# A change to a kernel

A Trainium2 kernel in raw Bass for eight cores. Each change is traced through the code before it is run; then its result is given, and at the end why.

## The inputs

From the reference program:

~~~python
kernel_name = 'mk_conv_preact_d2_conv_nchw384_r4_d43596'
_drawn_inputs = setup_inputs
def setup_inputs(seed: int=0):
    np.random.seed(seed)
    _w = jnp.asarray
    def _rec_inputs():
        import jax
        import jax.numpy as jnp
        _gk = jax.random.key(seed)
        x = -0.0001538 + 1 * jax.random.normal(jax.random.fold_in(_gk, 1), (16, 96, 32, 32), jnp.float32)
        return x
    x = _rec_inputs()
    def _L0_conv_setup():
        import jax, jax.numpy as jnp
        import numpy as np
        B, C, H, W = (16, 96, 32, 32)
        NUM_HEADS = 8
        HEAD_DIM = C // NUM_HEADS
        SCALE = HEAD_DIM ** (-0.5)
        key = jax.random.key(seed)
        k0, k1, k2, k3 = jax.random.split(key, 4)
        s = 0.02
        return {'x': jax.random.normal(k0, (B, C, H, W), dtype=jnp.float32), 'w_qkv': jax.random.normal(k1, (3 * C, C), dtype=jnp.float32) * s, 'w_proj': jax.random.normal(k2, (C, C), dtype=jnp.float32) * s, 'b_proj': jax.random.normal(k3, (C,), dtype=jnp.float32) * s}
    _L0_conv_all = _L0_conv_setup()
    _L0_conv_in = {k: v for k, v in _L0_conv_all.items() if k in ('w_qkv', 'w_proj', 'b_proj')}
    del _L0_conv_all
    def _L1_conv_setup():
        import jax, jax.numpy as jnp
        import numpy as np
        B, C, H, W = (32, 96, 28, 28)
        E, HID, K = (4, 96, 2)
        key = jax.random.key(seed)
        ks = jax.random.split(key, 5)
        x = jax.random.normal(ks[0], (B, C, H, W), jnp.float32)
        gate_w = jax.random.normal(ks[1], (C, E), jnp.float32) * 0.02
        gate_b = jnp.zeros((E,), jnp.float32)
        w1 = jax.random.normal(ks[2], (E, HID, C), jnp.float32) * 0.02
        b1 = jnp.zeros((E, HID), jnp.float32)
        w2 = jax.random.normal(ks[3], (E, C, HID), jnp.float32) * 0.02
        b2 = jnp.zeros((E, C), jnp.float32)
        return {'x': x, 'gate_w': gate_w, 'gate_b': gate_b, 'w1': w1, 'b1': b1, 'w2': w2, 'b2': b2}
    _L1_conv_all = _L1_conv_setup()
    _L1_conv_in = {k: v for k, v in _L1_conv_all.items() if k in ('gate_w', 'gate_b', 'w1', 'b1', 'w2', 'b2')}
    del _L1_conv_all
    return {'x': x, 'L0_conv_w_qkv': _L0_conv_in['w_qkv'], 'L0_conv_w_proj': _L0_conv_in['w_proj'], 'L0_conv_b_proj': _L0_conv_in['b_proj'], 'L1_conv_gate_w': _L1_conv_in['gate_w'], 'L1_conv_gate_b': _L1_conv_in['gate_b'], 'L1_conv_w1': _L1_conv_in['w1'], 'L1_conv_b1': _L1_conv_in['b1'], 'L1_conv_w2': _L1_conv_in['w2'], 'L1_conv_b2': _L1_conv_in['b2']}
def setup_inputs(seed=0):
    import zlib
    import numpy as np
    out = dict(_drawn_inputs(seed))
    spreads = {'L1_conv_gate_b': (0.0, 0.8), 'L1_conv_b1': (0.0, 0.324), 'L1_conv_b2': (0.0, 0.1)}
    factors = {'L0_conv_w_qkv': 8.0,
     'L0_conv_w_proj': 8.0,
     'L0_conv_b_proj': 3.049,
     'L1_conv_gate_w': 8.0}
    for name, (base, spread) in spreads.items():
        noise = np.random.default_rng([zlib.crc32(name.encode()), seed]).standard_normal(out[name].shape)
        drawn = base * np.exp(spread * noise) if base else spread * noise
        out[name] = jnp.asarray(drawn.astype(out[name].dtype))
    for name, factor in factors.items():
        out[name] = (out[name] * factor).astype(out[name].dtype)
    return out
~~~

## The kernel

This version passes the check below. Parts that the changes do not touch are left out, as marked.

~~~python
import struct
from contextlib import ExitStack
import concourse.bass as bass
from concourse import mybir
ALU = mybir.AluOpType
ACT = mybir.ActivationFunctionType
AX = mybir.AxisListType
F32 = mybir.dt.float32
BF16 = mybir.dt.bfloat16
I32 = mybir.dt.int32
CORES = 8
B, C, H, W = 16, 96, 32, 32
OWN = B // CORES
OTHERS = B - OWN
PASSES = OTHERS // OWN
N = H * W
NH, D = 8, 12
HG = 4
UNITS = NH // HG
GROUP = D * HG
SCALE = float(D) ** -0.5
P = 128
HALF = 512
HALVES = N // HALF
KT = N // P
QT = HALF // P
PARTS = 3
PAIRS = PARTS * PARTS * D
ROWS = PAIRS + PARTS
ONES0 = 96
VW = 32
LW = VW // UNITS
DW = NH * HALF // P
E, HID, K = 4, 96, 2
BLK = E * HID // P
SHARE = P // E
TWO_ONES = struct.unpack("f", struct.pack("I", 0x3F803F80))[0]
GRP = 3
# ... lines 39 to 44 stand in the diff
ALL = OWN * STEPS
UNIT = KT
NUNITS = ALL // UNIT
# ... lines 48 to 60 stand in the diff
def steps_end(m):
# ... lines 62 to 80 stand in the diff
NORM = STATS + 2
GATE = ALL + 1
# ... lines 83 to 87 left out
Y_BANKS = (MXB, MXB + 1, MXB + 2, ACC, MXB)
# ... lines 89 to 91 left out
def redo(b, what, half=None):
    return REDO * b + what if half is None else REDO * b + REDO_HALF + 6 * half + what
def misc_jobs(mixing):
    at = {}
    def put(slot, *job):
        at.setdefault(slot, []).append(job)
    for r in range(OWN):
        put(FIRST_MEANS + 2 * r, "mean", r)
        put(FIRST_MEANS + 2 * r + 1, "dev", r)
# ... lines 101 to 108 stand in the diff
    put(NORM + 2, "dev", OWN)
    put(GATE, "gate", 0)
    if mixing:
        for i, slot in enumerate(HIDDEN_SLOTS):
# ... lines 113 to 122 left out
        for half in range(HALVES):
# ... lines 124 to 127 left out
def wait(eng, sem, value):
    if value > 0:
        eng.wait_ge(sem, value)
def search_place(t, i):
    _, tile, tiles, first = MAXIMA[share(t)]
    h, r = divmod(HG * (t - first) + i, tiles * HALVES)
    return h, tile + r // HALVES, r % HALVES
def attention_mixture_kernel(nc, x, x_rest, wqk, wv, wp, gw, gb, w1, b1, w2, b2, b2_tiles, ident, gavg, spread_den,
                             one_row, expert_rows, out):
    with ExitStack() as ctx:
        def sb(name, shape, dt=F32):
            return ctx.enter_context(nc.sbuf_tensor(name, shape, dt))
        def fixed(name):
            return ctx.enter_context(nc.semaphore(name))
        pass_sems = []
        def sem(name):
            pass_sems.append(fixed(name))
            return pass_sems[-1]
        ps = ctx.enter_context(nc.psum_tensor("ps", [P, 8, HALF], F32))
        X = sb("X", [C, OWN, N])
        xn = sb("xn", [C, OWN, N])
        Qs = sb("Qs", [P, OWN, HALVES, UNITS, HG, HALF], BF16)
        Ks = sb("Ks", [P, OWN, UNITS, HG, N], BF16)
        V = [sb(f"V{i}", [P, KT, NH, VW]) for i in range(OWN)]
        qkf = sb("qkf", [C, 2, N])
        rest = qkf[:].rearrange("c w (i n) -> c (w i) n", n=HALF)
        parts_all = sb("parts_all", [P, 2, PARTS, N], BF16)
        parts = parts_all[0:C]
        probs = sb("probs", [P, 2, HG, HALF])
        acc_sb = [sb(f"acc_sb{i}", [P, HALF]) for i in range(HALVES)]
        den = [sb(f"den{i}", [P, HALF]) for i in range(HALVES)]
        lc = [sb(f"lc{i}", [P, DW]) for i in range(HALVES)]
# ... lines 160 to 165 stand in the diff
        mts = sb("mts", [MR, P])
        mparts = sb("mparts", [MR, PARTS, P], BF16)
        identity = sb("identity", [P, P])
        gavg_sb = sb("gavg_sb", [C, C])
        wqk_sb = sb("wqk_sb", [C, 2, C])
# ... lines 171 to 181 left out
        ones = sb("ones", [P, P])
        warm = sb("warm", [P, P + HALF], BF16)
        tables = sb("tables", [P, 2])
# ... lines 185 to 187 left out
        dev, var, sd, nt, sc, bi = (sb(n, [C, ROUNDS]) for n in ("dev", "var", "sd", "nt", "sc", "bi"))
# ... lines 189 to 192 left out
        scale = sb("scale", [P, OWN, KT])
# ... lines 194 to 206 left out
        coef = [sb(f"coef{k}", [P, E, KT]) for k in range(K)]
# ... lines 208 to 219 stand in the diff
        arrived = fixed("arrived")
        go = {n: fixed(f"go_{n}") for n in ("pe", "act", "dve", "pool")}
        queued, shifted = fixed("queued"), sem("shifted")
        saved, more_in, redone, stored_again = fixed("saved"), fixed("more_in"), fixed("redone"), fixed("stored_again")
        x_in = [[sem(f"x_in{b}{i}") for i in range(HALVES)] for b in range(OWN)]
        chain_v, chain_p = sem("chain_v"), sem("chain_p")
# ... lines 226 to 239 stand in the diff
        mparts_ready = sem("mparts_ready")
        mrow_in = [sem(f"mrow_in{i}") for i in range(2)]
        st_ready, exp_done, pv_done, acc_out = sem("st_ready"), sem("exp_done"), sem("pv_done"), sem("acc_out")
        lc_in, rl_ready, r_out, l_in = sem("lc_in"), sem("rl_ready"), sem("r_out"), sem("l_in")
        den_ready, on_ready = sem("den_ready"), sem("on_ready")
        first_spread, first_spread_out = sem("first_spread"), sem("first_spread_out")
        h_xn, e_in, e_out = sem("h_xn"), sem("e_in"), sem("e_out")
        scale_ready, cnt_in = sem("scale_ready"), sem("cnt_in")
        hid_ready, hid_out = sem("hid_ready"), sem("hid_out")
# ... lines 249 to 293 stand in the diff
                for k in range(PARTS):
                    sp.wait_ge(mparts_ready, PARTS * m + k + 1)
                    sp.dma_start(Qs[PAIRS + k:PAIRS + k + 1, b, half, g, :, tile * P:(tile + tiles) * P],
                                 mparts[0:HG * tiles, k, :]).then_inc(mrow_in[m % 2], 16)
            def collect_den(hh):
                half = hh % HALVES
                sp.wait_ge(acc_out, hh + 1)
                sp.dma_start(lc[half][:], acc_sb[half][D:P:LW, :]).then_inc(lc_in, 16)
            def spread_den_rows(hh):
                half = hh % HALVES
                sp.wait_ge(rl_ready, hh + 1)
                sp.dma_start(r_dram[half].rearrange("h (c w) -> (h c) w", w=DW), lc[half][:]).then_inc(r_out, 16)
# ... lines 306 to 341 stand in the diff
                todo[3 * UNIT + 1] = [(load_image_parts, 1)]
                for slot in sorted(todo):
# ... lines 344 to 378 stand in the diff
            run_pass()
            results = [(b, i, slice(i * HALF, (i + 1) * HALF)) for b in range(OWN) for i in range(HALVES)]
# ... lines 381 to 415 left out
        def _(pe):
            def run_pass(mixing):
                jobs, number = misc_jobs(mixing)
                def turn(*job):
# ... lines 420 to 426 stand in the diff
                def dev_(r):
                    pe.wait_ge(gn_in, 2 * r + 2)
                    turn("dev", r)
                    pe.matmul(ps[0:C, MISC, 0:1], gavg_sb[:], dev[:, r:r + 1],
                              start=True, stop=True).then_inc(misc_ready, 1)
# ... lines 432 to 442 stand in the diff
                    turn("v", b, i)
                    n = KT // 2
                    for k in range(n):
                        kt = i * n + k
                        mm = pe.matmul(ps[:, MISC, k * C:(k + 1) * C], xn[:, b, kt * P:(kt + 1) * P], wv_sb[:],
                                       start=True, stop=True)
                    mm.then_inc(misc_ready, 1)
# ... lines 450 to 457 stand in the diff
                    pe.wait_ge(negm_ready, m + 1)
                    turn("max", m)
                    pe.transpose(ps[0:rows, MISC, 0:P], negm[m % 2][:, 0:rows], identity[:]).then_inc(misc_ready, 1)
# ... lines 461 to 532 left out
                def do_jobs(slot):
                    for job in jobs.get(slot, ()):
                        does[job[0]](*job[1:])
                def score_t(a, j):
                    m = share(a)
                    u, tile, tiles, first = MAXIMA[m]
                    b, half, g = unit(u)
                    queries = tiles * P
# ... lines 541 to 546 stand in the diff
                        pe.wait_ge(exp_done, score + 1)
                    elif searched is not None:
                        pe.wait_ge(max_done, searched + 1)
                    for n in range(QT // tiles):
                        kt = (a - first) * (QT // tiles) + n
                        mm = pe.matmul(ps[:, bank, n * queries:(n + 1) * queries],
                                       Ks[0:ROWS, b, g, j, kt * P:(kt + 1) * P],
                                       Qs[0:ROWS, b, half, g, j, tile * P:tile * P + queries], start=True, stop=True)
                    mm.then_inc(st_ready, 1)
                def score_m(t, i):
# ... lines 557 to 568 stand in the diff
                              start=True, stop=True).then_inc(mx_ready, 1)
                def prob_v(a, part):
                    u, tile, tiles, first = MAXIMA[share(a)]
# ... lines 572 to 574 left out
                    todo = {1: (0,), 2: (1,), 3: (2, 3)}[part] if several == QT else (0,) if part == (2 if a < LATE // HG else 3) else ()
# ... lines 576 to 584 left out
                    for n in todo:
                        kt = (a - first) * several + n
                        for j in range(HG):
                            mm = pe.matmul(ps[VW * j:VW * (j + 1), ACC, tile * P:tile * P + queries],
                                           V[b][:, kt, HG * g + j, :], probs[:, a % 2, j, n * queries:(n + 1) * queries],
# ... lines 590 to 611 stand in the diff
                    for j in range(HG):
                        if a is not None:
# ... lines 614 to 616 left out
                        if a and j:
# ... lines 618 to 625 stand in the diff
                done, spreads = 0, 0
# ... lines 627 to 691 left out
        def _(act):
            def run_pass(mixing):
# ... lines 694 to 699 left out
                def v(b, i):
# ... lines 701 to 704 left out
                    src = ps[:, MISC, 0:n * C].rearrange("p (k h d) -> p k h d", k=n, d=D)
                    for g in range(UNITS):
                        heads = slice(HG * g, HG * (g + 1))
                        ins = nc.scalar.copy(V[b][:, i * n:(i + 1) * n, heads, LW * g:LW * g + D], src[:, :, heads, :])
                    ins.then_inc(misc_out, 1)
# ... lines 710 to 718 stand in the diff
                    left("max", m)
                    wait(act, mparts_ready, PARTS * m)
                    nc.scalar.copy(mts[0:rows], ps[0:rows, MISC, 0:P]).then_inc(misc_out, 1)
                def turn_(b):
                    left("turn", b)
                    nc.scalar.copy(scale_t[:, b], ps[0:KT, MISC, 0:P]).then_inc(misc_out, 1)
# ... lines 725 to 728 left out
                def do_jobs(slot):
                    for job in jobs.get(slot, ()):
                        if job[0] in does:
                            does[job[0]](*job[1:])
# ... lines 733 to 738 left out
                def copy_acc(hh):
                    act.wait_ge(pv_done, HSTEPS * (hh + 1))
                    wait(act, on_ready, hh - 1)
                    nc.scalar.copy(acc_sb[hh % HALVES][:], ps[:, ACC, :]).then_inc(acc_out, 1)
                deviation(0)
                def first_mid_part(i):
# ... lines 745 to 769 stand in the diff
                        if j == 2:
# ... lines 771 to 778 stand in the diff
                        weight_exp(0)
# ... lines 780 to 786 left out
                if mixing:
# ... lines 788 to 796 left out
                    for slot in range(SLOTS + 5, SLOTS + 8):
# ... lines 798 to 803 stand in the diff
            act.wait_ge(flags_ready, 1)
# ... lines 805 to 822 left out
        def _(dve):
            def over_e(v):
                return v.unsqueeze(2).broadcast_to([P, KT, E])
            def run_pass(mixing):
# ... lines 827 to 862 left out
                def seed(r):
# ... lines 864 to 867 left out
                    nc.vector.tensor_scalar(sc[:, it].bitcast(I32), sc[:, it].bitcast(I32), -1, GUESS,
                                            ALU.mult, ALU.add).then_inc(newton_in, 1)
                def normalise(r, half):
                    cols = slice(half * HALF, (half + 1) * HALF)
                    return nc.vector.tensor_scalar(xn[:, r % OWN, cols], X[:, r % OWN, cols], sc[:, r:r + 1],
                                                   bi[:, r:r + 1], ALU.mult, ALU.add)
# ... lines 874 to 888 stand in the diff
                    left("proj", hh)
                    nc.vector.tensor_tensor(X[:, b, cols], ps[0:C, MISC, :], X[:, b, cols], ALU.add).then_inc(misc_out, 1)
# ... lines 891 to 972 left out
                def do_jobs(slot):
                    for job in jobs.get(slot, ()):
                        if job[0] in does:
                            does[job[0]](*job[1:])
# ... lines 977 to 982 left out
                image_stats(0)
# ... lines 984 to 1012 stand in the diff
                                negm[m % 2][:, 0:HG * tiles].rearrange("p (h t) -> p h t", h=HG),
                                hm[u % 2][:, :, tile:tile + tiles, :], AX.X, ALU.max, negate=True).then_inc(negm_ready, 1)
# ... lines 1015 to 1101 left out
        def _(pool):
            def run_pass(mixing):
# ... lines 1104 to 1131 left out
                def split_max(m):
                    rows = HG * MAXIMA[m][2]
                    pool.wait_ge(misc_out, number["max", m] + 1)
                    if m:
                        pool.wait_ge(mrow_in[(m - 1) % 2], 16 * PARTS * ((m - 1) // 2 + 1))
                    split([mparts[0:rows, i, :] for i in range(PARTS)], mts[0:rows], max_parts)
                def split_qk(which):
# ... lines 1139 to 1149 stand in the diff
                    pool.wait_ge(l_in, 16 * (hh + 1))
                    if hh >= HALVES:
                        pool.wait_ge(misc_ready, number["proj", hh - HALVES] + 1)
                    nc.gpsimd.tensor_tensor(on[half][:], acc_sb[half][:], den[half][:], ALU.mult).then_inc(on_ready, 1)
                todo = {}
                for m in range(len(MAXIMA)):
# ... lines 1156 to 1165 stand in the diff
                todo[UNIT + 2] = [(split_qk, 0)]
# ... lines 1167 to 1170 left out
                if mixing:
                    for half in range(HALVES):
                        cols = slice(half * HALF, (half + 1) * HALF)
                        pool.wait_ge(y_out, half + 1)
# ... lines 1175 to 1180 stand in the diff
                for g in range(UNITS):
                    ins = nc.gpsimd.memset(V[i][:, :, HG * g:HG * (g + 1), LW * g + D:LW * g + D + 1], 1.0)
                ins.then_inc(set_up, 1)
            nc.gpsimd.memset(ones[:], 1.0).then_inc(set_up, 1)
# ... lines 1185 to 1202 left out
    wqk = np.stack([w[i].reshape(UNITS, HG, D, C).transpose(3, 0, 2, 1).reshape(C, C) for i in range(2)], axis=1)
# ... lines 1204 to 1241 left out
~~~

## The check

Each version is built for the chip and then run in the instruction-level simulator with its race detector on. The run must end, and the outputs must be finite and agree with the reference within bounds. A version can fail by a data race, a semaphore race, a deadlock, NaN or inf, wrong values, a read of memory that it has not written, or a refusal by the build. The simulator fills memory that was never written with NaN and refuses most reads of bytes that still belong to an earlier tile. The race detector takes semaphore waits and drains, with what follows from them, as order. Queue order serves between TensorE's matmuls and transposes, except in the row-tile case below; on another engine it does not order a compute instruction's write after an earlier compute instruction's read, whatever the distance. It also counts as data races, when nothing orders them, two engines on one PSUM bank and 32-partition quadrant, reads included; two matmuls from different row tiles of one tiling mode into one bank and quadrant; and two Pool instructions in which different Q7 cores both read or both write the same 16 partitions, the cores being counted from each operand's start partition. A wait on an engine's compute instruction covers its earlier compute instructions. Most reads of SBUF or PSUM bytes last written under another tensor's name are refused, padding included.

## Change 1, to the kernel above

~~~diff
--- before.py
+++ after.py
@@ -39,6 +39,7 @@
 EPS = 1e-5
 DURING_SEARCH = OWN
 GUESS = 0x5F3759DF
+LEAST = -3.0e38
 NEWTON_STEPS = 3
 ROUNDS = 2 * OWN
 STEPS = KT * UNITS * HALVES
@@ -48,13 +49,14 @@
 HSTEPS = UNITS * KT
 LEAD = 11
 SLOTS = ALL + LEAD
-START = 5
-FIRST_SHARES = (1,) * QT
-MAXIMA = tuple((0, sum(FIRST_SHARES[:i]), n, sum(FIRST_SHARES[:i]) * UNIT // QT)
-               for i, n in enumerate(FIRST_SHARES)) + tuple((u, 0, QT, UNIT * u) for u in range(1, NUNITS))
+SHARED = HG * QT
+MAXIMA = tuple((u, 0, QT, UNIT * u) for u in range(NUNITS))
 SC, MXB, ACC, MISC = 0, 3, 6, 7
 ROT = 3
-FIRST_BANKS = (SC, SC + 1, SC + 2, ACC)
+PAD_BANKS = (SC, SC + 1, SC + 2)
+PIECE_BANKS = (MXB + 2, ACC, ACC, ACC)
+SECOND_BANKS = (SC, SC + 1, SC + 2, ACC)
+SECOND = {UNIT: (0,), UNIT + 1: (1,), UNIT + 2: (2, 3)}
 FIRST_MEANS = -5
 def share(t):
     return max(m for m, (_, _, _, first) in enumerate(MAXIMA) if first <= t)
@@ -62,19 +64,19 @@
     _, _, tiles, first = MAXIMA[m]
     return first + tiles * UNIT // QT
 def attended(slot):
-    if slot >= UNIT + LEAD:
-        return slot - LEAD
-    return {START + a * (UNIT + LEAD - START) // UNIT: a for a in range(UNIT)}.get(slot)
+    return slot - LEAD if slot >= LEAD else None
+def searched(t):
+    return SHARED + HG * (t - UNIT)
 LATE = HG * (ALL - LEAD)
-LATE_RING = (SC, SC + 1, SC + 2, MXB + 1, MXB + 2, MXB)
+LATE_RING = (SC, SC + 1, SC + 2, MXB, MXB + 1, MXB + 2)
 SCORE_BANKS = [SC + i % ROT for i in range(LATE)] + [
     LATE_RING[(LATE % ROT + n) % len(LATE_RING)] for n in range(HG * LEAD)]
 def tile_before(i):
     before = [n for n in range(i) if SCORE_BANKS[n] == SCORE_BANKS[i]]
     if before:
         return before[-1], None
-    searched = [m for m in range(HG * ALL) if MXB + m % ROT == SCORE_BANKS[i]]
-    return None, searched[-1] if searched else None
+    last = [m for m in range(searched(ALL)) if MXB + m % ROT == SCORE_BANKS[i]]
+    return None, last[-1] if last else None
 def acc_slot(hh):
     return LEAD + HSTEPS * (hh + 1)
 STATS = acc_slot(1) + 13
@@ -101,8 +103,8 @@
     for m in range(len(MAXIMA)):
         put(steps_end(m), "max", m)
     for i in range(2):
-        put(i - 1, "v", 0, i)
-        put(START + 1 + 3 * i, "v", 1, i)
+        put(UNIT - 2 + i, "v", 0, i)
+        put(UNIT + 1 + i, "v", 1, i)
     for hh in range(OWN * HALVES - 1):
         put(acc_slot(hh) + 8, "proj", hh)
     put(NORM, "mean", OWN)
@@ -160,6 +162,8 @@
         den_t = sb("den_t", [P, QT * NH])
         den_rows = sb("den_rows", [P, QT * P])
         on = [sb(f"on{i}", [P, HALF]) for i in range(HALVES)]
+        q0, k1, kd = on[0], den[0], den[1]
+        raise_by = probs[:].rearrange("p t h n -> p (t h) n")
         MR = HG * QT
         hm = [sb(f"hm{i}", [P, HG, QT, HALVES]) for i in range(2)]
         negm = [sb(f"negm{i}", [P, MR]) for i in range(2)]
@@ -208,12 +212,12 @@
         coef_t = sb("coef_t", [E * KT, P])
         expert_sb = sb("expert_sb", [E * KT, KT, P])
         b2_tiles_sb = sb("b2_tiles_sb", [E * KT, KT, C])
-        q_dram = nc.dram_tensor("q_scratch", (OWN, HALVES, UNITS, PARTS * D, HG * HALF), BF16).ap()
-        k_dram = nc.dram_tensor("k_scratch", (OWN, UNITS, PARTS * D, HG * N), BF16).ap()
+        q_dram = nc.dram_tensor("q_scratch", (OWN, HALVES, PARTS, UNITS, D, HG * HALF), BF16).ap()
+        k_dram = nc.dram_tensor("k_scratch", (OWN, PARTS, UNITS, D, HG * N), BF16).ap()
         r_dram = nc.dram_tensor("r_scratch", (HALVES, NH, HALF), F32).ap()
         queue = nc.dram_tensor("queue", (OTHERS, C, N), F32).ap()
         queue_next = nc.dram_tensor("queue_next", (OTHERS - OWN, C, N), F32).ap()
-        w_first, w_in = [fixed(f"w_first{i}") for i in range(2)], fixed("w_in")
+        w_mean, w_qk, w_in = fixed("w_mean"), fixed("w_qk"), fixed("w_in")
         key_ones, v_zero, set_up, chain_s = fixed("key_ones"), fixed("v_zero"), fixed("set_up"), fixed("chain_s")
         warm_set, flags_ready = fixed("warm_set"), fixed("flags_ready")
         stored = fixed("stored")
@@ -226,14 +230,14 @@
         gn_in, gn_sd, gn_out = sem("gn_in"), sem("gn_sd"), sem("gn_out")
         newton_in, newton_out = sem("newton_in"), sem("newton_out")
         xn_first, xn_ready = sem("xn_first"), sem("xn_ready")
-        first_mm, first_hi, first_rest, first_mid, first_parts = (
-            sem("first_mm"), sem("first_hi"), sem("first_rest"), sem("first_mid"), sem("first_parts"))
-        first_parts_v = sem("first_parts_v")
+        pad_mm, q0_ready, k1_ready, kd_ready = sem("pad_mm"), sem("q0_ready"), sem("k1_ready"), sem("kd_ready")
+        differ, raised_by = sem("differ"), sem("raised_by")
+        first_mm, first_hi, first_rest = sem("first_mm"), sem("first_hi"), sem("first_rest")
+        first_mid, first_mid_p, first_parts = sem("first_mid"), sem("first_mid_p"), sem("first_parts")
         second_mm, second_out, parts_ready = sem("second_mm"), sem("second_out"), sem("parts_ready")
-        k_out = [[sem(f"k_out{b}{g}") for g in range(UNITS)] for b in range(OWN)]
-        q_out = [[[sem(f"q_out{b}{i}{g}") for g in range(UNITS)] for i in range(HALVES)] for b in range(OWN)]
+        k_out = [[sem(f"k_out{b}{k}") for k in range(PARTS)] for b in range(OWN)]
+        q_out = [[sem(f"q_out{b}{i}") for i in range(HALVES)] for b in range(OWN)]
         k_in = [[sem(f"k_in{b}{g}") for g in range(UNITS)] for b in range(OWN)]
-        qk_more = sem("qk_more")
         q_in = [[[sem(f"q_in{b}{i}{g}") for g in range(UNITS)] for i in range(HALVES)] for b in range(OWN)]
         misc_ready, misc_out = sem("misc_ready"), sem("misc_out")
         mx_ready, max_done, negm_ready = sem("mx_ready"), sem("max_done"), sem("negm_ready")
@@ -249,45 +253,37 @@
         y_ready, y_out = sem("y_ready"), sem("y_out")
         res_ready = [sem(f"res_ready{b}") for b in range(OWN)]
         PIECES = ((1, 0), (1, 1), (0, 0), (0, 1))
-        POOL_PIECES, DVE_PIECES = (0, 3), (1, 2)
-        WEIGHTS_FIRST = ((gavg_sb, gavg), (wqk_sb, wqk))
+        K_PIECES, Q_PIECES = (0, 1), (2, 3)
         WEIGHTS = ((wv_sb, wv), (identity, ident), (wp_sb, wp), (gw_sb, gw), (w1_sb, w1), (b1_sb, b1), (w2_sb, w2),
                    (b2_sb, b2), (spread_sb, spread_den), (one_row_sb, one_row))
         W_ALL = 16 * (len(WEIGHTS) + 1)
         WEIGHTS_MORE = ((expert_sb, expert_rows), (b2_tiles_sb, b2_tiles))
-        def k_stored(b, g):
-            return 16 * PARTS if (b, g) == (0, 0) else 16
+        def q_stored(b, half):
+            return 16 * PARTS if (b, half) == (0, 0) else 16
         def unit(u):
             b, i = divmod(u, HALVES * UNITS)
             return b, i // UNITS, i % UNITS
         block = ctx.enter_context(nc.Block())
         @block.sync
         def _(sp):
-            def store_k(b, g, ks=slice(0, PARTS)):
-                sp.dma_start(k_dram[b, g].rearrange("(k d) (h n) -> (d h) k n", d=D, n=N)[:, ks],
-                             parts[g * GROUP:(g + 1) * GROUP, 1, ks]).then_inc(k_out[b][g], 16)
-            def store_q(b, half, g, ks=range(PARTS)):
-                for k in ks:
-                    sp.dma_start(q_dram[b, half, g].rearrange("(d k) (h n) -> d k h n", k=PARTS, n=HALF)[:, k],
-                                 parts[g * GROUP:(g + 1) * GROUP, 0, k, half * HALF:(half + 1) * HALF]).then_inc(
-                                     q_out[b][half][g], 16)
-            def load_k(b, g, pair=None):
-                sp.wait_ge(k_out[b][g], k_stored(b, g))
-                heads = slice(0, HG) if pair is None else slice(2 * pair, 2 * pair + 2)
-                n = (heads.stop - heads.start) * N
-                first = heads.start * N
-                sp.dma_start(Ks[0:PAIRS, b, g, heads].rearrange("p h n -> p (h n)"),
-                             k_dram[b, g, :, first:first + n].unsqueeze(1).broadcast_to(
-                                 [PARTS * D, PARTS, n])).then_inc(qk_more if pair else k_in[b][g], 16)
-            def load_q(b, half, g, pair=None):
-                sp.wait_ge(q_out[b][half][g], 16 * PARTS)
-                heads = slice(0, HG) if pair is None else slice(2 * pair, 2 * pair + 2)
-                n = (heads.stop - heads.start) * HALF
-                first = heads.start * HALF
+            def store_k(b, k):
+                sp.dma_start(k_dram[b, k].rearrange("g d (h n) -> (g d h) n", n=N), parts[:, 1, k]).then_inc(
+                    k_out[b][k], 16)
+            def store_q_part(b, half, k):
+                sp.dma_start(q_dram[b, half, k].rearrange("g d (h n) -> (g d h) n", n=HALF),
+                             parts[:, 0, k, half * HALF:(half + 1) * HALF]).then_inc(q_out[b][half], 16)
+            def store_q(b, half):
+                sp.dma_start(q_dram[b, half].rearrange("k g d (h n) -> (g d h) k n", n=HALF),
+                             parts[:, 0, :, half * HALF:(half + 1) * HALF]).then_inc(q_out[b][half], 16)
+            def load_k(b, g, k):
+                sp.wait_ge(k_out[b][k], 16)
+                sp.dma_start(Ks[k * PARTS * D:(k + 1) * PARTS * D, b, g].rearrange("p h n -> p (h n)"),
+                             k_dram[b, k, g].unsqueeze(1).broadcast_to([D, PARTS, HG * N])).then_inc(k_in[b][g], 16)
+            def load_q(b, half, g):
+                sp.wait_ge(q_out[b][half], q_stored(b, half))
                 for c in range(PARTS):
-                    sp.dma_start(Qs[c * PARTS * D:(c + 1) * PARTS * D, b, half, g, heads].rearrange("p h n -> p (h n)"),
-                                 q_dram[b, half, g, :, first:first + n]).then_inc(
-                                     qk_more if pair else q_in[b][half][g], 16)
+                    sp.dma_start(Qs[c * PARTS * D:(c + 1) * PARTS * D, b, half, g].rearrange("p h n -> p (h n)"),
+                                 q_dram[b, half, :, g].rearrange("k d n -> d k n")).then_inc(q_in[b][half][g], 16)
             def place_max(m):
                 u, tile, tiles, _ = MAXIMA[m]
                 b, half, g = unit(u)
@@ -306,36 +302,32 @@
                 sp.wait_ge(r_out, 16 * (hh + 1))
                 sp.dma_start(den[half][:], r_dram[half].unsqueeze(1).broadcast_to([NH, LW, HALF])).then_inc(l_in, 16)
             def run_pass():
-                sp.wait_ge(first_hi, 2)
-                store_k(0, 0, slice(0, 1))
-                sp.wait_ge(first_hi, 3)
-                store_q(0, 0, 0, (0,))
-                sp.wait_ge(first_mid, 2)
-                store_k(0, 0, slice(1, 2))
-                sp.wait_ge(first_parts, 1)
-                sp.wait_ge(first_parts_v, 1)
-                store_k(0, 0, slice(2, 3))
-                sp.wait_ge(first_mid, 3)
-                store_q(0, 0, 0, (1,))
-                sp.wait_ge(first_parts_v, 2)
-                store_q(0, 0, 0, (2,))
+                sp.wait_ge(first_hi, len(K_PIECES))
+                store_k(0, 0)
+                sp.wait_ge(first_mid, len(K_PIECES))
+                store_k(0, 1)
+                sp.wait_ge(first_hi, len(K_PIECES) + 1)
+                store_q_part(0, 0, 0)
+                sp.wait_ge(first_parts, len(K_PIECES))
+                store_k(0, 2)
+                sp.wait_ge(first_mid_p, 1)
+                store_q_part(0, 0, 1)
                 sp.wait_ge(key_ones, 1)
-                load_k(0, 0, 0)
-                for pair in range(2):
-                    load_q(0, 0, 0, pair)
-                load_k(0, 0, 1)
-                store_k(0, 1)
-                store_q(0, 0, 1)
-                load_k(0, 1)
+                for k in range(PARTS):
+                    load_k(0, 1, k)
+                sp.wait_ge(first_parts, len(K_PIECES) + 1)
+                store_q_part(0, 0, 2)
                 load_q(0, 0, 1)
+                for k in range(PARTS):
+                    load_k(0, 0, k)
+                load_q(0, 0, 0)
                 todo = {}
                 for m in range(len(MAXIMA)):
                     todo.setdefault(steps_end(m) + 0.5, []).append((place_max, m))
                 for hh in range(OWN * HALVES - 1):
                     todo.setdefault(acc_slot(hh) + 0.6, []).append((collect_den, hh))
                     todo.setdefault(acc_slot(hh) + 3.6, []).append((spread_den_rows, hh))
-                todo[0] = [(store_half, 1)]
-                todo[0.2] = [(load_half, 1)]
+                todo[UNIT] = [(store_half, 1), (load_half, 1)]
                 todo[2 * UNIT + 1] = [(store_image, 0)]
                 todo[2 * UNIT + 2] = [(load_image_parts, 0)]
                 todo[3 * UNIT] = [(store_image, 1)]
@@ -344,35 +336,33 @@
                     for do, which in todo[slot]:
                         do(which)
             def store_half(half):
-                sp.wait_ge(first_parts, len(POOL_PIECES))
-                for g in range(UNITS):
-                    store_q(0, half, g)
+                sp.wait_ge(first_parts, len(PIECES))
+                store_q(0, half)
             def load_half(half):
                 for g in range(UNITS):
                     load_q(0, half, g)
             def store_image(qk):
                 sp.wait_ge(parts_ready, PARTS * (qk + 1))
-                for g in range(UNITS):
-                    if qk == 0:
-                        for half in range(HALVES):
-                            store_q(1, half, g)
-                    else:
-                        store_k(1, g)
+                if qk == 0:
+                    for half in range(HALVES):
+                        store_q(1, half)
+                else:
+                    for k in range(PARTS):
+                        store_k(1, k)
             def load_image_parts(qk):
                 for g in range(UNITS):
                     if qk == 0:
                         for half in range(HALVES):
                             load_q(1, half, g)
                     else:
-                        load_k(1, g)
+                        for k in range(PARTS):
+                            load_k(1, g, k)
             def load_image(b, src):
                 for half in range(HALVES):
                     cols = slice(half * HALF, (half + 1) * HALF)
                     sp.dma_start(X[:, b, cols], src[b, :, cols]).then_inc(x_in[b][half], 16)
-            load_image(0, x)
-            for i, (dst, src) in enumerate(WEIGHTS_FIRST):
-                sp.dma_start(dst[:], src).then_inc(w_first[i], 16)
-            load_image(1, x)
+            for b in range(OWN):
+                load_image(b, x)
             for dst, src in WEIGHTS:
                 sp.dma_start(dst[:], src).then_inc(w_in, 16)
             sp.dma_start(gb_sb[:], gb.partition_broadcast(P)).then_inc(w_in, 16)
@@ -420,7 +410,7 @@
                     wait(pe, misc_out, number[job])
                 def mean(r):
                     if r == 0:
-                        pe.wait_ge(w_first[0], 16)
+                        pe.wait_ge(w_mean, 16)
                     pe.wait_ge(gn_in, 2 * r + 1)
                     turn("mean", r)
                     pe.matmul(ps[0:C, MISC, 0:2], gavg_sb[:], mv[:, r], start=True, stop=True).then_inc(misc_ready, 1)
@@ -432,11 +422,34 @@
                 def keep_warm(n, bank):
                     for _ in range(n):
                         pe.matmul(ps[:, bank, :], warm[:, 0:P], warm[:, P:], start=True, stop=True)
-                def project_first(qk, half, i):
-                    pe.wait_ge(w_first[1], 16)
-                    pe.wait_ge(xn_first, half + 1)
-                    pe.matmul(ps[0:C, FIRST_BANKS[i], :], wqk_sb[:, qk, :], xn[:, 0, half * HALF:(half + 1) * HALF],
+                def project_pad(qk, half, i):
+                    pe.wait_ge(w_qk, 16)
+                    pe.wait_ge(xn_first, HALVES if half or i else 1)
+                    for j in range(HG):
+                        mm = pe.matmul(ps[VW * j:VW * j + D, PAD_BANKS[i], :], wqk_sb[:, qk, j:GROUP:HG],
+                                       xn[:, 0, half * HALF:(half + 1) * HALF], start=True, stop=True)
+                    mm.then_inc(pad_mm, 1)
+                def project_first(i):
+                    which, half = PIECES[i]
+                    wait(pe, first_rest, i - 1)
+                    pe.matmul(ps[0:C, PIECE_BANKS[i], :], wqk_sb[:, which, :], xn[:, 0, half * HALF:(half + 1) * HALF],
                               start=True, stop=True).then_inc(first_mm, 1)
+                def difference(n):
+                    qt, j = divmod(n, HG)
+                    if n == 0:
+                        pe.wait_ge(q0_ready, 1)
+                        pe.wait_ge(k1_ready, 1)
+                        pe.wait_ge(kd_ready, 1)
+                    wait(pe, raised_by, n - ROT + 1)
+                    pe.matmul(ps[:, SC + n % ROT, :], q0[VW * j:VW * j + D, qt * P:(qt + 1) * P],
+                              kd[VW * j:VW * j + D, :], start=True, stop=True).then_inc(differ, 1)
+                def score_half(n):
+                    qt, j = divmod(n, HG)
+                    if MXB + n % ROT == PIECE_BANKS[0] and n < ROT:
+                        pe.wait_ge(first_rest, 1)
+                    wait(pe, max_done, n - ROT + 1)
+                    pe.matmul(ps[:, MXB + n % ROT, :], q0[VW * j:VW * j + D, qt * P:(qt + 1) * P],
+                              k1[VW * j:VW * j + D, :], start=True, stop=True).then_inc(mx_ready, 1)
                 def v(b, i):
                     if b == 1:
                         pe.wait_ge(xn_ready, 1)
@@ -450,8 +463,10 @@
                 def project_second(i):
                     which, half = PIECES[i]
                     pe.wait_ge(xn_ready, 1)
-                    pe.wait_ge(first_rest, i + 1)
-                    pe.matmul(ps[0:C, FIRST_BANKS[i], :], wqk_sb[:, which, :], xn[:, 1, half * HALF:(half + 1) * HALF],
+                    if i == 0:
+                        pe.wait_ge(raised_by, SHARED)
+                        pe.wait_ge(first_rest, len(PIECES))
+                    pe.matmul(ps[0:C, SECOND_BANKS[i], :], wqk_sb[:, which, :], xn[:, 1, half * HALF:(half + 1) * HALF],
                               start=True, stop=True).then_inc(second_mm, 1)
                 def max_(m):
                     rows = HG * MAXIMA[m][2]
@@ -541,6 +556,8 @@
                     i = HG * a + j
                     if a == first and j == 0:
                         pe.wait_ge(mrow_in[m % 2], 16 * PARTS * (m // 2 + 1))
+                        pe.wait_ge(k_in[b][g], 16 * PARTS)
+                        pe.wait_ge(q_in[b][half][g], 16 * PARTS)
                     bank = SCORE_BANKS[i]
                     score, searched = tile_before(i)
                     if score is not None:
@@ -557,12 +574,10 @@
                     u, tile, tiles, first = MAXIMA[share(t)]
                     b, half, g = unit(u)
                     h, qt, kh = search_place(t, i)
-                    m = HG * t + i
+                    m = searched(t) + i
                     if t % UNIT == 0 and i == 0:
-                        pe.wait_ge(k_in[b][g], 16)
+                        pe.wait_ge(k_in[b][g], 16 * PARTS)
                         pe.wait_ge(q_in[b][half][g], 16 * PARTS)
-                    if t == 1 and i == 0:
-                        pe.wait_ge(qk_more, 16 + 16 * PARTS)
                     wait(pe, max_done, m - ROT + 1)
                     pe.matmul(ps[:, MXB + m % ROT, :], Qs[0:PAIRS, b, half, g, h, qt * P:(qt + 1) * P],
                               Ks[0:PAIRS, b, g, h, kh * HALF:(kh + 1) * HALF],
@@ -590,22 +605,34 @@
                                            start=a % HSTEPS == 0 and n == 0, stop=a % HSTEPS == HSTEPS - 1)
                         if n == several - 1:
                             mm.then_inc(pv_done, 1)
-                keep_warm(8, MXB)
+                for bank in PAD_BANKS:
+                    keep_warm(2, bank)
+                keep_warm(2, MXB)
                 do_jobs(FIRST_MEANS)
                 keep_warm(2, MXB)
                 do_jobs(FIRST_MEANS + 1)
                 keep_warm(8, MXB)
-                for i, (which, half) in enumerate(PIECES):
-                    project_first(which, half, i)
-                keep_warm(18, MXB)
+                project_pad(0, 0, 0)
+                project_pad(1, 1, 1)
                 do_jobs(FIRST_MEANS + 2)
-                keep_warm(2, MXB)
+                project_pad(1, 0, 2)
                 do_jobs(FIRST_MEANS + 3)
-                keep_warm(2, MXB)
-                pe.wait_ge(w_in, W_ALL)
-                do_jobs(-1)
-                keep_warm(2, MXB)
-                for slot in range(SLOTS):
+                for i in K_PIECES:
+                    project_first(i)
+                for n in range(SHARED + 2):
+                    if n == 5:
+                        project_first(2)
+                    if n == 10:
+                        project_first(3)
+                    if n == 13:
+                        pe.wait_ge(w_in, W_ALL)
+                        do_jobs(UNIT - 2)
+                    if n < SHARED:
+                        difference(n)
+                    if n >= 2:
+                        score_half(n - 2)
+                do_jobs(UNIT - 1)
+                for slot in range(UNIT, SLOTS):
                     a = attended(slot)
                     if a == 0:
                         pe.wait_ge(second_out, len(PIECES))
@@ -618,8 +645,8 @@
                             prob_v(a - 1, j)
                         if j == 2:
                             do_jobs(slot)
-                    if slot < len(PIECES):
-                        project_second(slot)
+                    for i in SECOND.get(slot, ()):
+                        project_second(i)
                 keep_warm(3, SCORE_BANKS[HG * (ALL - 1) - 1])
                 for j in range(1, HG):
                     prob_v(ALL - 1, j)
@@ -710,9 +737,8 @@
                 def second_qk(i):
                     which, half = PIECES[i]
                     act.wait_ge(second_mm, i + 1)
-                    act.wait_ge(first_parts, len(POOL_PIECES))
-                    act.wait_ge(first_parts_v, len(DVE_PIECES))
-                    nc.scalar.copy(qkf[:, which, half * HALF:(half + 1) * HALF], ps[0:C, FIRST_BANKS[i], :]).then_inc(
+                    act.wait_ge(first_parts, len(PIECES))
+                    nc.scalar.copy(qkf[:, which, half * HALF:(half + 1) * HALF], ps[0:C, SECOND_BANKS[i], :]).then_inc(
                         second_out, 1)
                 def max_(m):
                     rows = HG * MAXIMA[m][2]
@@ -745,25 +771,48 @@
                     which, half = PIECES[i]
                     act.wait_ge(first_rest, i + 1)
                     nc.scalar.copy(parts[:, which, 1, half * HALF:(half + 1) * HALF], rest[:, i]).then_inc(first_mid, 1)
-                for i, (which, half) in enumerate(PIECES):
+                def first_hi_part(i):
+                    which, half = PIECES[i]
                     act.wait_ge(first_mm, i + 1)
                     nc.scalar.copy(parts[:, which, 0, half * HALF:(half + 1) * HALF],
-                                   ps[0:C, FIRST_BANKS[i], :]).then_inc(first_hi, 1)
-                    if i:
-                        first_mid_part(i - 1)
-                first_mid_part(len(PIECES) - 1)
+                                   ps[0:C, PIECE_BANKS[i], :]).then_inc(first_hi, 1)
+                def raise_(n):
+                    act.wait_ge(differ, n + 1)
+                    wait(act, max_done, n - 2 * HG + 1)
+                    nc.scalar.activation(raise_by[:, n % (2 * HG)], ps[:, SC + n % ROT, :], ACT.Relu).then_inc(raised_by, 1)
+                act.wait_ge(gn_out, 1)
+                nc.scalar.activation(xn[:, 0, HALF:N], X[:, 0, HALF:N], ACT.Identity, bias=bi[:, 0:1],
+                                     scale=sc[:, 0:1]).then_inc(xn_first, 1)
+                act.wait_ge(pad_mm, 2)
+                nc.scalar.copy(k1[:], ps[:, PAD_BANKS[1], :]).then_inc(k1_ready, 1)
                 deviation(1)
-                nc.scalar.activation(tables[:, 0:1], tables[:, 0:1], ACT.Exp, scale=0.0)
+                first_hi_part(0)
+                first_hi_part(1)
+                raise_(0)
+                first_mid_part(0)
+                raise_(1)
+                first_mid_part(1)
+                for n in range(2, SHARED):
+                    raise_(n)
+                    if n == 4:
+                        first_hi_part(2)
+                    if n == 8:
+                        first_hi_part(3)
+                    if n == SHARED - 2:
+                        do_jobs(UNIT - 2)
                 act.wait_ge(gn_out, 2)
                 nc.scalar.activation(xn[:, 1, :], X[:, 1, :], ACT.Identity, bias=bi[:, 1:2],
                                      scale=sc[:, 1:2]).then_inc(xn_ready, 1)
-                do_jobs(-1)
-                for slot in range(SLOTS + 1):
+                do_jobs(UNIT - 1)
+                nc.scalar.activation(tables[:, 0:1], tables[:, 0:1], ACT.Exp, scale=0.0)
+                for slot in range(UNIT, SLOTS + 1):
                     a = attended(slot)
                     for j in range(HG):
                         if a is not None and a < ALL:
                             if j == 0:
                                 wait(act, pv_done, a - 1)
+                            if a == 0 and j == 0:
+                                act.wait_ge(max_done, SHARED)
                             act.wait_ge(st_ready, HG * a + j + 1)
                             nc.scalar.activation(probs[:, a % 2, j, :], ps[:, SCORE_BANKS[HG * a + j], :], ACT.Exp,
                                                  scale=SCALE).then_inc(exp_done, 1)
@@ -771,8 +820,8 @@
                             if a and a % HSTEPS == 0:
                                 copy_acc(a // HSTEPS - 1)
                             do_jobs(slot)
-                    if slot < len(PIECES):
-                        second_qk(slot)
+                    for i in SECOND.get(slot, ()):
+                        second_qk(i)
                     if slot == GATE + 1:
                         gate_exp(0)
                     if slot == GATE + 3:
@@ -798,6 +847,8 @@
                         do_jobs(slot)
                 else:
                     weight_exp(1)
+            nc.scalar.dma_start(gavg_sb[:], gavg).then_inc(w_mean, 16)
+            nc.scalar.dma_start(wqk_sb[:], wqk).then_inc(w_qk, 16)
             act.wait_ge(warm_set, 2)
             nc.scalar.activation(tables[:, 1:2], tables[:, 0:1], ACT.Sqrt)
             run_pass(True)
@@ -874,15 +925,17 @@
                 def first_rest_of(i):
                     which, half = PIECES[i]
                     dve.wait_ge(first_hi, i + 1)
-                    nc.vector.tensor_tensor(rest[:, i], ps[0:C, FIRST_BANKS[i], :],
+                    nc.vector.tensor_tensor(rest[:, i], ps[0:C, PIECE_BANKS[i], :],
                                             parts[:, which, 0, half * HALF:(half + 1) * HALF],
                                             ALU.subtract).then_inc(first_rest, 1)
-                def first_last_of(i):
-                    which, half = PIECES[i]
-                    cols = slice(half * HALF, (half + 1) * HALF)
-                    dve.wait_ge(first_mid, i + 1)
-                    nc.vector.tensor_tensor(parts[:, which, 2, cols], rest[:, i], parts[:, which, 1, cols],
-                                            ALU.subtract).then_inc(first_parts_v, 1)
+                def largest(n):
+                    qt, j = divmod(n, HG)
+                    dve.wait_ge(raised_by, n + 1)
+                    dve.wait_ge(mx_ready, n + 1)
+                    tile_ = raise_by[:, n % (2 * HG)]
+                    nc.vector.tensor_tensor_reduce(out=tile_, in0=ps[:, MXB + n % ROT, :], in1=tile_, scale=1.0,
+                                                   scalar=LEAST, op0=ALU.add, op1=ALU.max,
+                                                   accum_out=hm[0][:, j, qt, 0:1]).then_inc(max_done, 1)
                 def proj(hh):
                     b, half = divmod(hh, HALVES)
                     cols = slice(half * HALF, (half + 1) * HALF)
@@ -984,29 +1037,38 @@
                 do_jobs(FIRST_MEANS)
                 do_jobs(FIRST_MEANS + 1)
                 inverse(0)
-                for half in range(HALVES):
-                    normalise(0, half).then_inc(xn_first, 1)
-                for i in range(len(PIECES) - 1):
-                    first_rest_of(i)
-                for i in DVE_PIECES:
-                    first_last_of(i)
-                first_rest_of(len(PIECES) - 1)
+                normalise(0, 0).then_inc(xn_first, 1)
                 image_stats(1)
+                dve.wait_ge(pad_mm, 1)
+                nc.vector.tensor_copy(q0[:], ps[:, PAD_BANKS[0], :]).then_inc(q0_ready, 1)
                 do_jobs(FIRST_MEANS + 2)
+                dve.wait_ge(pad_mm, 3)
+                dve.wait_ge(k1_ready, 1)
+                nc.vector.tensor_tensor(kd[:], ps[:, PAD_BANKS[2], :], k1[:], ALU.subtract).then_inc(kd_ready, 1)
                 do_jobs(FIRST_MEANS + 3)
+                first_rest_of(0)
                 inverse(1)
-                for slot in range(SLOTS + 1):
+                first_rest_of(1)
+                for qt in range(QT):
+                    for j in range(HG):
+                        largest(HG * qt + j)
+                    if qt < len(Q_PIECES):
+                        first_rest_of(Q_PIECES[qt])
+                dve.wait_ge(max_done, SHARED)
+                nc.vector.tensor_scalar(negm[0][:].rearrange("p (h t) -> p h t", h=HG), hm[0][:, :, :, 0], -1.0, None,
+                                        ALU.mult).then_inc(negm_ready, 1)
+                for slot in range(UNIT, SLOTS + 1):
                     if slot < ALL:
                         m = share(slot)
                         u, tile, tiles, _ = MAXIMA[m]
                         for i in range(HG):
-                            n = HG * slot + i
+                            n = searched(slot) + i
                             h, qt, kh = search_place(slot, i)
                             dve.wait_ge(mx_ready, n + 1)
                             nc.vector.tensor_reduce(hm[u % 2][:, h, qt, kh:kh + 1], ps[:, MXB + n % ROT, :],
                                                     AX.X, ALU.max).then_inc(max_done, 1)
                         if slot + 1 == steps_end(m):
-                            dve.wait_ge(max_done, HG * (slot + 1))
+                            dve.wait_ge(max_done, searched(slot + 1))
                             if m >= 2:
                                 dve.wait_ge(misc_ready, number["max", m - 2] + 1)
                             nc.vector.tensor_reduce(
@@ -1139,11 +1201,10 @@
                     pool.wait_ge(second_out, 2 if which == 1 else 4)
                     if which == 0:
                         for half in range(HALVES):
-                            for g in range(UNITS):
-                                pool.wait_ge(q_out[0][half][g], 16 * PARTS)
+                            pool.wait_ge(q_out[0][half], q_stored(0, half))
                     else:
-                        for g in range(UNITS):
-                            pool.wait_ge(k_out[0][g], k_stored(0, g))
+                        for k in range(PARTS):
+                            pool.wait_ge(k_out[0][k], 16)
                     split([parts[:, which, i, :] for i in range(PARTS)], qkf[:, which], qk_parts)
                 def normalise_out(hh):
                     half = hh % HALVES
@@ -1156,10 +1217,15 @@
                     todo.setdefault(steps_end(m), []).append((split_max, m))
                 for hh in range(OWN * HALVES - 1):
                     todo.setdefault(acc_slot(hh) + 7.5, []).append((normalise_out, hh))
-                for i in POOL_PIECES:
-                    which, half = PIECES[i]
+                for i, (which, half) in enumerate(PIECES):
                     cols = slice(half * HALF, (half + 1) * HALF)
-                    pool.wait_ge(first_mid, i + 1)
+                    if i in K_PIECES:
+                        pool.wait_ge(first_mid, i + 1)
+                    else:
+                        pool.wait_ge(first_rest, i + 1)
+                        nc.gpsimd.tensor_tensor(parts[:, which, 1, cols], rest[:, i],
+                                                ones[0:C, 0:1].broadcast_to([C, HALF]), ALU.mult).then_inc(first_mid_p, 1)
+                        pool.wait_ge(first_mid_p, i - len(K_PIECES) + 1)
                     nc.gpsimd.tensor_tensor(parts[:, which, 2, cols], rest[:, i], parts[:, which, 1, cols],
                                             ALU.subtract).then_inc(first_parts, 1)
                 todo[NORM + 2.5] = [(newton, DURING_SEARCH)]
@@ -1175,6 +1241,7 @@
                         nc.gpsimd.tensor_tensor(res[:, 0, cols], res[:, 0, cols], X[:, 0, cols], ALU.add).then_inc(res_ready[0], 1)
             nc.gpsimd.memset(Ks[ONES0:P].rearrange("p s g h n -> p (s g h n)").bitcast(F32), TWO_ONES).then_inc(key_ones, 1)
             pool.wait_ge(key_ones, 1)
+            pool.wait_ge(xn_first, HALVES)
             for i in range(OWN):
                 nc.gpsimd.memset(V[i][:], 0.0).then_inc(v_zero, 1)
                 pool.wait_ge(v_zero, i + 1)
~~~

### Trace

1. The hunks in order.
- Constants: `LEAST`, `SHARED = 16`, `MAXIMA` whole units, `PAD_BANKS` (0,1,2), `PIECE_BANKS` (5,6,6,6), `SECOND_BANKS` (0,1,2,6), `SECOND`; `attended`, `searched`, `LATE_RING`, `tile_before`.
- Jobs: the "v" slots move.
- Buffers: `q0`, `k1`, `kd` name `on[0]`, `den[0]`, `den[1]`; `raise_by` views `probs` as 8 tiles.
- DRAM scratch layouts and semaphores: `w_mean`, `w_qk`, `pad_mm`, `q0_ready`, `k1_ready`, `kd_ready`, `differ`, `raised_by`, `first_mid_p`, regrouped `k_out` and `q_out`.
- SP: stores and loads per part.
- PE: `project_pad`, `project_first`, `difference`, `score_half`, a new prologue.
- ACT: half of the first normalisation, `k1` copy, `raise_`, two weight DMAs.
- DVE: half of the normalisation, `q0`, `kd`, `largest`, the `negm` reduction.
- Pool: middle parts of Q, all last parts, a wait before the V memsets.

2. Slots. `MAXIMA[0]` is (0,0,4,0), ending at slot 8. The loops start at `UNIT` = 8. `searched(8)` = 16, and the first unit makes `SHARED` = 16 maxima, so `max_done` continues at 17 in slot 8. `attended(11)` = 0. The counts agree.

3. Semaphore count. `k_out` goes from 4 to 6, `q_out` from 8 to 4, six pad and difference names and `first_mid_p` come in, `first_parts_v` and `qk_more` leave. The net is +3. The Trainium skill's overview gives 256 per NeuronCore, and the printed lists stay far below that.

4. Scratch stores. `store_k(b, k)` writes rows (g, d, h) from 96 partitions, and with GROUP = 48 the row order is g, then d, then h, as `wqk` lays the columns. `load_k` puts 12 rows, each three times, on partitions 36k to 36k+35; `load_q` puts d, k pairs on each block of 36. The product therefore meets every pair of parts. Each load increments `k_in[b][g]` by 16, three in all, and the waits ask for 48. The full total is what is awaited, so the three increments cannot be mistaken for one another.

5. `project_pad` and unwritten rows. The matmuls write partitions 32j to 32j+11 only, while `nc.vector.tensor_copy(q0[:], ps[:, PAD_BANKS[0], :])` reads all 128. `for bank in PAD_BANKS: keep_warm(2, bank)` writes all 128 partitions of banks 0 to 2 with 512 columns beforehand, so nothing unwritten is read.

6. Row tiles. `difference(n)` contracts 12 rows from partition 32j, so successive n use different row tiles. n = 0, 1, 2 use banks 0, 1, 2. n = 3 returns to bank 0 after `raised_by` >= 1, an ACT instruction that waited for `differ` >= 1. n = 15 waits for 13, and its bank was last used by n = 12. `score_half` does the same through `max_done`. Is bank 5 free at `score_half(2)`? It waits for `first_rest` >= 1, which follows both reads of piece 0. This holds.

7. The `raise_by` ring. `raise_(8)` reuses tile 0 after `max_done` >= 1, so `largest(0)` has read and written it. The first softmax exponent waits for `max_done` >= 16. Closed by `act.wait_ge(max_done, SHARED)`.

8. `xn_first`. It now has two writers. DVE: `normalise(0, 0).then_inc(xn_first, 1)`. ACT: `nc.scalar.activation(xn[:, 0, HALF:N], ...).then_inc(xn_first, 1)`. Does anything order one before the other? ACT waits only for `gn_out` >= 1, and no printed ACT wait names the DVE normalisation. DVE issues its instruction after `inverse(0)` without a wait on ACT's. The two increments are thus unordered.

9. The waits on it. `pe.wait_ge(xn_first, HALVES if half or i else 1)` gives 1 for `project_pad(0, 0, 0)` and 2 for the other two. The value 2 needs both increments and is sound, as is Pool's `pool.wait_ge(xn_first, HALVES)`. The value 1 is meant for DVE's half 0, columns 0 to 511, which the matmul reads. ACT's increment, for columns 512 to 1023, meets it just as well. If ACT finishes first, PE reads columns that DVE is still writing. No other PE wait before this matmul covers the normalisation: `w_qk` is a DMA, and the earlier "mean" and "dev" turns come before it. This is a wait that different increments can meet, on every schedule.

10. `project_first` in bank 6. Pieces 1, 2 and 3 share it, and the wait is `wait(pe, first_rest, i - 1)`. Piece 2 waits for `first_rest` >= 1, which covers piece 0 in bank 5, whereas bank 6 holds piece 1 until `first_rest_of(1)`. Is that closed elsewhere? Before n = 5, PE has passed `difference(4)`, needing `raised_by` >= 2, and `score_half(2)`, needing no `max_done`. `raise_(1)` comes after `first_hi_part(1)`, so ACT's read is done, but before `first_mid_part(1)`, the line that waits for `first_rest` >= 2. DVE's read of piece 1, after `inverse(1)`, is unordered with PE's write: a data race in bank 6. Piece 3, at n = 10, follows `score_half(7)` with `max_done` >= 5; `largest(4)` comes after `first_rest_of(2)`, so that one closes.

11. `k1` and `kd`. `kd` waits for `pad_mm` >= 3 and `k1_ready`, and reads bank 2 and SBUF `k1`. `difference(0)` waits for `q0_ready`, `k1_ready` and `kd_ready`, so banks 0 to 2 have been read before they are overwritten. As for operands, `tensor_tensor_reduce` takes one PSUM and one SBUF input, within the PSUM page's limit of one PSUM tensor input for VectorE.

12. Pool parts. For Q pieces, `first_mid_p` is incremented by Pool alone and awaited in turn, before the last part reads the middle one. SP's `first_mid_p` >= 1 is piece 2, the stored one. `first_hi` >= 3 likewise has one writer.

13. Weighing. Two faults remain. The wait for 1 on `xn_first` is reached at the first projection, ahead of the bank 6 overwrite at n = 5, and it has two unordered increments whatever the timing. The bank 6 overlap is a data race that comes later. The forecast is that the race detector first reports the semaphore race on `xn_first`, with a data race as the less likely first report.

Verdict before the run: it fails with a semaphore race (chance of passing: 3 in 100).

### Result

The version failed with a semaphore race.

~~~text
SemaphoreRace: PE (I-524) waits for semaphore $132 xn_first >= 1, which can be met by DVE (I-5315) (incremented it to 1) and also by Activation (I-3808) (incremented it to 2): on hardware the wait may pass after either.
~~~

## Trying a fix

Steps 8 and 9 found it: PE's wait for `xn_first` >= 1 is met by DVE (I-5315) or Activation (I-3808). Waiting for `HALVES` needs both and no new semaphore. Step 10's open bank 6 overwrite is mended too: piece 2 must wait for `first_rest` >= 2.

~~~diff
--- before.py
+++ after.py
@@ -425,5 +425,5 @@
                 def project_pad(qk, half, i):
                     pe.wait_ge(w_qk, 16)
-                    pe.wait_ge(xn_first, HALVES if half or i else 1)
+                    pe.wait_ge(xn_first, HALVES)
                     for j in range(HG):
                         mm = pe.matmul(ps[VW * j:VW * j + D, PAD_BANKS[i], :], wqk_sb[:, qk, j:GROUP:HG],
@@ -432,5 +432,5 @@
                 def project_first(i):
                     which, half = PIECES[i]
-                    wait(pe, first_rest, i - 1)
+                    wait(pe, first_rest, i if i > 1 else 0)
                     pe.matmul(ps[0:C, PIECE_BANKS[i], :], wqk_sb[:, which, :], xn[:, 0, half * HALF:(half + 1) * HALF],
                               start=True, stop=True).then_inc(first_mm, 1)
~~~

Both increments are needed for 2, so their order no longer matters. `first_rest_of(1)` and its `first_hi` wait now precede piece 2's write; both need only matmuls PE has already issued, so no deadlock follows. Piece 3's wait for 3 was already implied. The main risk is a fault hidden so far, such as Pool reading `ones` without a printed wait, or a left-out dependency of `inverse(1)`. Chance of passing: 77 in 100.

The patched version passed the check.

The pass confirms that no race is reported with both waits raised; the patched version was not run on a chip. The wait for `HALVES` cures the ambiguity but orders more than needed: `project_pad(0, 0, 0)` reads only DVE's half and now also waits for ACT's, giving up that overlap. The `first_rest` hunk was not run alone, so the pass does not prove that it was needed. That `inverse(1)` allows the wait rested on left-out lines.

## Why change 1 failed

The rule comes from the message: a wait below the total that either of two unordered engines' increments can meet is a semaphore race. An increment that the wait does not count is safe if it is ordered after the wait or after the increments that the wait counts; nothing orders ACT's in either way here. Before the change DVE raised `xn_first` for both halves in order, so `half + 1` named the half. For bank 6, a write must wait for the last reader; before, each first piece had its own bank.

A chip could be harmed: the overview page says the engines run in parallel and synchronize only through semaphores. If ACT finished first, PE could read columns 0 to 511 before DVE had finished writing them.

The trace in hindsight. Step 9 decided it, on step 8's two writers. Step 9's "on every schedule" stands for the ambiguous wait; harm needs ACT to finish first.

Step 1's "the `negm` reduction" is a `tensor_scalar` that only negates; the verdict does not turn on it. Step 10's fault holds in the code: `i - 1` gives 1 for i = 2. The patched version waits for 2 there and, for piece 3, for 3. The message reports only the semaphore race, so the failing run does not show that data race. The later pass bears out the closures that the other steps found, in the simulator only.

Step 8 rested on printed waits; the bodies of `inverse` and `deviation`, with any waits inside them, are left out, and it is the message that confirms that either increment can meet the wait.

To carry over. When half of a buffer's writing moves to another engine that increments the same semaphore, check every wait below the total. With equal increments, as here, unless the increment that the wait does not count is ordered after the wait, or after the increments that it counts, the wait no longer says which half is done.
